# A change to a kernel

A Trainium2 kernel in raw Bass. Each change is traced through the code before it is run; then its result is given, and at the end why.

## The inputs

From the reference program:

~~~python
kernel_name = 'mk_metaformer_d4_conv_nchw128_r2_08458f'
~~~

The reference program's inputs, by name, type and shape:

~~~text
x: float32 [4, 64, 128, 128]
L0_conv_qkv_w: float32 [192, 64]
L0_conv_proj_w: float32 [64, 64]
L0_conv_proj_b: float32 [64]
L0_conv_bias_table: float32 [225, 4]
L0_ffn_gate_w: float32 [32, 64]
L0_ffn_gate_b: float32 [32]
L0_ffn_weight1: float32 [32, 65, 256]
L0_ffn_weight2: float32 [32, 257, 64]
L1_conv_gamma: float32 [64]
L1_conv_beta: float32 [64]
L1_conv_w_lbp: float32 [64, 64, 3, 3]
L1_conv_w_1x1: float32 [64, 64, 1, 1]
L1_conv_b_1x1: float32 [64]
L1_ffn_router_w: float32 [64, 8]
L1_ffn_router_b: float32 [8]
L1_ffn_expert_w: float32 [8, 64, 64]
L1_ffn_expert_b: float32 [8, 64]
L2_conv_kernel_td: float32 [64, 1, 9, 64]
L2_conv_kernel_dt: float32 [64, 1, 9, 64]
L2_conv_kernel_lr: float32 [64, 1, 9, 64]
L2_conv_kernel_rl: float32 [64, 1, 9, 64]
L2_ffn_gate_w: float32 [32, 64]
L2_ffn_gate_b: float32 [32]
L2_ffn_weight1: float32 [32, 65, 256]
L2_ffn_weight2: float32 [32, 257, 64]
L3_conv_w_d: float32 [4, 64, 1, 1, 1]
L3_conv_w_u: float32 [4, 64, 1, 3, 3]
L3_conv_w_r: float32 [4, 64, 1, 3, 3]
L3_conv_w_l: float32 [4, 64, 1, 3, 3]
L3_conv_bn_d: float32 [4, 4, 64]
L3_conv_bn_u: float32 [4, 4, 64]
L3_conv_bn_r: float32 [4, 4, 64]
L3_conv_bn_l: float32 [4, 4, 64]
L3_ffn_router_w: float32 [64, 8]
L3_ffn_router_b: float32 [8]
L3_ffn_expert_w: float32 [8, 64, 64]
L3_ffn_expert_b: float32 [8, 64]
~~~

## The kernel

This version passes the check below. Parts that the changes do not touch are left out, as marked.

~~~python
import numpy as np
import concourse.bass as bass
from concourse import mybir
from contextlib import ExitStack
FP32 = mybir.dt.float32
ALU = mybir.AluOpType
ACT = mybir.ActivationFunctionType
AX = mybir.AxisListType
B, C, H, W = 4, 64, 128, 128
S = H * W
class Link:
    def __init__(self, eng, sem):
        self.eng, self.sem, self.base, self.n = eng, sem, 0, 0
# ... lines 14 to 29 left out
class Arena:
# ... lines 31 to 36 left out
    def sb(self, name, shape, dt=FP32):
        return self.ctx.enter_context(self.nc.sbuf_tensor(f"{self.stage}_{name}", shape, dt))
    def ps(self, name, shape, dt=FP32):
        return self.ctx.enter_context(self.nc.psum_tensor(f"{self.stage}_{name}", shape, dt))
    def sem(self, name):
        self.sems.append(self.nc.alloc_semaphore(name=f"{self.stage}_{name}"))
        return self.sems[-1]
def eye(pool, link, m):
    link(pool.memset(m, 0.0))
    link(pool.affine_select(out=m, in_=m, compare_op=ALU.not_equal, fill=1.0, base=0,
                            pattern=[[-1, 128]], channel_multiplier=1))
# ... lines 48 to 69 left out
def stage_window_attention(nc, x, qkv_w, proj_w, proj_b, bias_table, tok):
    WS, NH, SHIFT = 8, 4, 4
    STEP = 4
    NSTEP = W // WS // STEP
    T = STEP * WS * WS
    STRIPS = H // WS
    NX = 4
    SCALE = float(C // NH) ** -0.5
    EPS = 1e-6
    with ExitStack() as ctx:
# ... lines 80 to 96 left out
        bias = a.sb("bias", [128, 2, 2, NH, 64])
        cut = a.sb("cut", [128, 3, 64])
        xs = a.sb("xs", [128, NX, 8, 128])
# ... lines 100 to 102 left out
        qs = a.sb("qs", [128, STEP, 2, 64])
        ks = a.sb("ks", [128, NH, T])
        vs = a.sb("vs", [128, NSTEP, STEP, 128])
# ... lines 106 to 126 left out
        x_in = [a.sem(f"x_in{i}") for i in range(NX)]
# ... lines 128 to 185 left out
        def _(sp):
# ... lines 187 to 200 left out
            def load(bp, i, n, k):
                sp.wait_ge(x1_ready, n + 1)
                for half, r in enumerate(halves(i)):
                    src = x[bass.ds(2 * bp, 2), :, bass.ds(r, 4), :].rearrange("g c h w -> (g c) h w")
# ... lines 205 to 362 left out
        def _(act):
            act.wait_ge(w_turned, 1)
            act.activation(w_cols[:, :, :].rearrange("p m c -> p (m c)"), pL[:, :], ACT.Copy).then_inc(w_ready, 1)
            def save_qk(s, j):
                act.wait_ge(qkv_ready, s + 2)
                act.wait_ge(scores_ready, s + 1)
                for g in range(2):
                    act.activation(qs[:, :, g, :], pQK[:, 0, :].rearrange("p (w q) -> p w q", q=64), ACT.Copy,
                                   scale=gmask[:, g:g + 1])
# ... lines 372 to 386 left out
            def save_proj(u, j, n, par):
# ... lines 388 to 390 left out
                cols = yr[:, par, :, 4 * 8 * j:4 * 8 * j + 32].rearrange("p r (w c) -> p w r c", c=WS)
                act.activation(cols, pO[:, 1, :].rearrange("p (w r c) -> p w r c", w=STEP, r=WS), ACT.Identity,
                               bias=pb[:, 0:1]).then_inc(yr_ready, 1)
# ... lines 394 to 397 left out
            def log(m, half):
                rows = slice(4 * half, 4 * half + 4)
                act.wait_ge(var_ready, 2 * m + half + 1)
                act.activation(sq[:, rows, :].rearrange("p r c -> p (r c)"), pL[:, :], ACT.Ln,
                               bias=eps[:, 0:1]).then_inc(log_ready, 1)
# ... lines 403 to 564 left out
def stage_choice_ffn(nc, stage, tok, gate_w, gate_b, weight1, weight2):
    E, K, HID = 32, 8, 256
    TS = 8
    TILE = 128 * TS
# ... lines 569 to 571 left out
    with ExitStack() as ctx:
# ... lines 573 to 585 left out
        xs = a.sb("xs", [128, B, TS, C])
# ... lines 587 to 592 left out
        at = a.sb("at", [128, K], U32)
# ... lines 594 to 600 left out
        rows = a.sb("rows", [128, K, C])
# ... lines 602 to 620 left out
        pC = a.ps("pC", [128, 512])
# ... lines 622 to 631 left out
        x_in = [a.sem(f"x_in{i}") for i in range(B)]
# ... lines 633 to 648 left out
        rows_in = a.sem("rows_in")
# ... lines 650 to 723 left out
        def _(dve):
# ... lines 725 to 740 left out
            def scale(t, b, n):
# ... lines 742 to 794 left out
        def _(act):
# ... lines 796 to 809 left out
            def save_logits(t, b, n):
# ... lines 811 to 814 left out
                for m in range(2):
                    act.activation(out[:, m, :, :], pG[m][:, :].rearrange("q (j p) -> q j p", p=128), ACT.Identity,
                                   bias=gb[:, 0:1]).then_inc(logits_saved, 1)
# ... lines 818 to 836 left out
        def _(pe):
# ... lines 838 to 846 left out
            def turn(t, b, n):
# ... lines 848 to 887 left out
            for j in range(K):
# ... lines 889 to 892 left out
                for k in range(j, K):
                    m = same_before[:, j % 2, :] if k == j else same[:, j % 2, k, :]
                    ins = pe.matmul(pB[:, k:k + 1], m, ones[:, 0:1], start=(j == 0 and k == 0), stop=(k == j),
                                    skip_group_check=True)
                ins.then_inc(summed, 1)
def stage_conv_bn(nc, tok, gamma, beta, w_lbp, w_1x1, b_1x1):
    TS = 8
    TILE = 128 * TS
    R, P2 = TILE // W, W // 2
# ... lines 902 to 904 left out
    with ExitStack() as ctx:
        a = Arena(nc, ctx, "cb")
        ident = a.sb("ident", [128, 128])
        halves = a.sb("halves", [128, 128])
        ones = a.sb("ones", [1, 128])
        brow = a.sb("brow", [1, 2, C])
        bias = a.sb("bias", [128, 1, 2, C])
# ... lines 912 to 920 left out
        xs = a.sb("xs", [128, B, TS, C])
# ... lines 922 to 931 left out
        pC = [a.ps(f"pC{i}", [128, 512]) for i in range(2)]
# ... lines 933 to 941 left out
        x_in = [a.sem(f"x_in{i}") for i in range(B)]
# ... lines 943 to 960 left out
        conv_ready = a.sem("conv_ready")
# ... lines 962 to 968 left out
        def over_strips(eng, body, link=None, per=0):
# ... lines 970 to 986 left out
        def _(sp):
# ... lines 988 to 990 left out
            for p in range(2):
                part = slice(64 * p, 64 * p + 64)
# ... lines 993 to 1062 left out
        def _(dve):
# ... lines 1064 to 1075 left out
            for m, pi, po, tap in parity_blocks(3, 1):
                rows, cols = slice(64 * pi, 64 * pi + 64), slice(64 * po, 64 * po + 64)
# ... lines 1078 to 1088 left out
            def scale(t, b, n):
# ... lines 1090 to 1114 left out
            def add_relu(b, i, n, par):
                dve.wait_ge(conv_ready, n + 3)
                dve.wait_ge(mixed, n + 1)
                dve.scalar_tensor_tensor(y[:, par, :, :].rearrange("p r w -> p (r w)"), pC[par][:, :], 0.0,
                                         u_flat(b, i), ALU.max, ALU.add).then_inc(y_ready, 1)
            def u_flat(b, i):
                return u[:, :, :, :].rearrange("p b r w -> p (b r w)")[:, bass.ds((b * H + i * R) * P2, R * P2)]
            def add_rest(n, par):
# ... lines 1123 to 1125 left out
                dve.tensor_tensor(h[:, par, :, :].rearrange("p t c -> p (t c)"),
                                  xs[:, par, :, :].rearrange("p t c -> p (t c)"), pY[par][:, :], ALU.add).then_inc(sum_ready, 1)
# ... lines 1128 to 1132 left out
        def _(act):
# ... lines 1134 to 1138 left out
            def root(t, b, n):
                s = st[:, b, 1, :]
                act.wait_ge(var_ready, n + 3)
                act.activation(s, s, ACT.Sqrt, bias=eps[:, 0:1], scale=1.0 / C).then_inc(std_ready, 1)
            def save(t, b, n):
                act.wait_ge(h_turned, n + 5)
                dst = u[:, b, bass.ds(t * R, R), :].rearrange("q r (a j) -> q j r a", j=TS // 2)
# ... lines 1146 to 1149 left out
            act.activation(mv[:, 4:5], pC[1][:, 0:1], ACT.Sqrt, bias=eps[:, 1:2]).then_inc(bn_std, 1)
            act.wait_ge(bn_ready, 1)
            def normalise(b, i, n, par, top, bottom):
                act.wait_ge(conv_ready, n + 1)
# ... lines 1154 to 1159 left out
                src = u[:, b, bass.ds(i * R + r0 - 1, r1 - r0), :]
# ... lines 1161 to 1170 left out
        def _(pe):
# ... lines 1172 to 1177 left out
            pe.transpose(pC[0][:, 0:128], w1_rows[:, :], ident[:, :]).then_inc(w_turned, 1)
# ... lines 1179 to 1183 left out
            pe.sem_inc(conv_ready, 1)
            def turn(t, b, n):
# ... lines 1186 to 1192 left out
            for k in range(2):
                pe.wait_ge(mean_in, k + 1)
                pe.matmul(pC[k][:, 0:1], halves[:, :], mv[:, k:k + 1], start=True, stop=True).then_inc(mean_out, 1)
            def convolve(n, par):
# ... lines 1197 to 1202 left out
                ins.then_inc(conv_ready, 1)
# ... lines 1204 to 1229 left out
def stage_top2_ffn(nc, stage, tok, router_w, router_b, expert_w, expert_b, gate_rows, rows=None, image=None):
    E = 8
    TS = 8
    J = 2 * TS
    TILE = 128 * TS
# ... lines 1235 to 1237 left out
    XR = 6
    HR = 3
    with ExitStack() as ctx:
# ... lines 1241 to 1247 left out
        xs = a.sb("xs", [128, XR, 2, TS, C] if rows is None else [128, TS, C])
# ... lines 1249 to 1278 left out
        x_in = [a.sem(f"x_in{i}") for i in range(XR if rows is None else 1)]
# ... lines 1280 to 1305 left out
        def over_beats(eng, body, link=None, per=0):
# ... lines 1307 to 1318 left out
        def tokens(m):
            return tok[m * 2 * TILE:(m + 1) * 2 * TILE, :].rearrange("(a p j) c -> p a (j c)", a=2, j=TS)
# ... lines 1321 to 1332 left out
        def _(sp):
# ... lines 1334 to 1342 left out
            def load(m):
                since(sp, out_ready, 2 * (m - XR) + 2)
                sp.dma_start(xs[:, m % XR, :, :, :].rearrange("p a j c -> p a (j c)"),
                             tokens(m)).then_inc(x_in[m % XR], 16)
            def load_columns(t):
                since(sp, joined, t)
                sp.dma_start(xs[:, :, :].rearrange("p t c -> p (t c)"), tokens_of_columns(t)).then_inc(x_in[0], 16)
# ... lines 1350 to 1353 left out
            def spread_gates(m, i):
                sp.wait_ge(g_out[m % 2], 16 * (m // 2 + 1))
                for q in range(4):
                    since(sp, mixed, 8 * (m - 1) + 4 * i + q + 1)
                    src = gate_rows[m, 2 * q:2 * q + 2, 1024 * i:1024 * i + 1024]
                    sp.dma_start(z[:, i, q, :], src.partition_broadcast(C)).then_inc(g_in[i][q], 16)
            def store(m):
                if rows is None:
                    sp.wait_ge(y_ready, 2 * m + 2)
                    sp.dma_start(tokens(m), y[:, m % 2, :, :, :].rearrange("p a j c -> p a (j c)")).then_inc(stored[m % 2], 16)
                elif (m + 1) * J % W == 0:
                    b = m * J // W
                    sp.wait_ge(y_ready, 2 * m + 2)
                    for cs in (slice(16 * i, 16 * i + 16) for i in range(4)):
                        dst = image[b:b + 1, cs, :, :].rearrange("a c (r s) w -> s r (a c) w", s=2)
                        for s in range(2):
                            src = rows[H // 2 * s:H // 2 * (s + 1), cs, b:b + 1, :].rearrange("p c a w -> p c (a w)")
                            sp.dma_start(dst[s], src).then_inc(stored[0], 16)
# ... lines 1372 to 1404 left out
        def _(pool):
# ... lines 1406 to 1411 left out
            if rows is not None:
                def join(m):
                    for i in range(2):
                        pool.wait_ge(x_in[0], 32 * m.n + 16 * i + 16)
                        pool.tensor_tensor(x_of(m, i), x_of(m, i), xs[:, :, :], ALU.add).then_inc(joined, 1)
                over_beats(pool, join)
        @block.vector
        def _(dve):
# ... lines 1420 to 1427 left out
            def stats(m):
                if rows is None:
                    dve.wait_ge(x_in[m.k], m.q * 16 + 16)
# ... lines 1431 to 1441 left out
                dve.tensor_tensor(var, var, rest, ALU.add).then_inc(var_ready, 1)
# ... lines 1443 to 1501 left out
        def _(act):
            act.wait_ge(const_ready, 1)
            def root(m):
                act.wait_ge(var_ready, m.n + 1)
                act.activation(mom[:, 2, :], mom[:, 2, :], ACT.Sqrt, bias=eps[:, 0:1], scale=1.0 / C).then_inc(std_ready, 1)
            def normalise(m, i):
# ... lines 1508 to 1510 left out
                for j in range(TS):
                    at = slice(TS * i + j, TS * i + j + 1)
                    ins = act.activation(h[:, i, j, 0:C - 1, :], bcast(x[:, j, 0:C - 1], C - 1, 2), ACT.Identity,
                                         bias=nm[:, m.k % 2, at], scale=sd[:, m.k % 2, at])
# ... lines 1515 to 1582 left out
        def _(pe):
            pe.wait_ge(const_ready, 1)
            pe.wait_ge(b_in, 16 * 2)
            def turn(m, i):
# ... lines 1587 to 1658 left out
def stage_sweeps(nc, tok, kernels):
    TS = 8
    TILE = 128 * TS
    R, P2 = TILE // W, W // 2
# ... lines 1663 to 1670 left out
    with ExitStack() as ctx:
# ... lines 1672 to 1678 left out
        xs = a.sb("xs", [128, B, TS, C])
# ... lines 1680 to 1688 left out
        pC = [a.ps(f"pC{i}", [128, 512]) for i in range(2)]
# ... lines 1690 to 1697 left out
        x_in = [a.sem(f"x_in{i}") for i in range(B)]
# ... lines 1699 to 1709 left out
        conv_ready = [a.sem(f"conv_ready{c}") for c in range(2)]
# ... lines 1711 to 1713 left out
        put_back = a.sem("put_back")
# ... lines 1715 to 1728 left out
        def over_steps(eng, sweep, body):
            g0 = sweep * STEPS
            par0 = FIRST[sweep]
            def at(t, k):
# ... lines 1733 to 1735 left out
            with eng.Fori(0, (STEPS - 1) // 2) as t:
                for k in (1, 2):
                    body(at(t, k), g0 + 2 * t + k, (par0 + k) % 2)
            body(at(STEPS // 2, 1), g0 + STEPS, (par0 + STEPS) % 2)
        FIRST = [0, 1, 0, 1]
        def block_rows(c, w0):
            v = tok[2 * c * S:(2 * c + 2) * S, :].rearrange("(q m w) c -> q m w c", m=2, w=W)
            return v[:, :, bass.ds(w0, BL), :]
        def exchange(n, half, odd):
            b, q = n // (CHUNKS // B), n % (CHUNKS // B)
            v = y[64 * half:64 * half + 64, bass.ds(b, 1), bass.ds(16 * q, 16), :]
            return v.rearrange("p a (r m) w -> p m (a r) w", m=2)[:, odd, :, :]
        def over_chunks(eng, body):
            with eng.Fori(0, CHUNKS // 2) as t:
                for k in range(2):
                    body(2 * t + k, k)
        def over_blocks(eng, body):
            body(0, 0, True)
            with eng.Fori(0, NB // 2 - 1) as t:
# ... lines 1755 to 1758 left out
        def _(sp):
# ... lines 1760 to 1764 left out
            with sp.Fori(0, NT) as t:
                for b in range(B):
                    sp.wait_ge(centered, B * t + b + 1)
                    sp.dma_start(xs[:, b, :, :], tok[bass.ds(b * S + t * TILE, TILE), :].rearrange(
                        "(p j) c -> p j c", j=TS)).then_inc(x_in[b], 16)
# ... lines 1770 to 1780 left out
            with sp.Fori(0, NB // 2 - 1) as t:
# ... lines 1782 to 1792 left out
        def _(pool):
            link = Link(pool, pool_done)
            for s in (var_ready, put_back, u_saved):
# ... lines 1796 to 1810 left out
            def center(t, b, n):
                pool.wait_ge(mean_ready, n + 1)
                pool.wait_ge(h_turned, n + 1)
                pool.tensor_tensor(h[:, b, :, :], xs[:, b, :, :], bcast(st[:, b, 0, :], TS), ALU.subtract).then_inc(centered, 1)
# ... lines 1815 to 1821 left out
        def _(dve):
            link = Link(dve, dve_done)
            dve.wait_ge(const_ready, 1)
            for s in range(4):
# ... lines 1826 to 1833 left out
                for m, pi, po, tap in parity_blocks(KW, KW // 2):
                    rows, cols = slice(64 * pi, 64 * pi + 64), slice(64 * po, 64 * po + 64)
                    ins = dve.tensor_copy(wc[rows, s, m + 2, cols], k_tap[rows, tap, :])
                ins.then_inc(k_ready, 1)
                dve.wait_ge(k_ready, s + 1)
            def total(t, b, n):
                dve.wait_ge(x_in[b], 16 * (t + 1))
                dve.tensor_reduce(st[:, b, 0, :], xs[:, b, :, :], AX.X, ALU.add).then_inc(total_ready, 1)
# ... lines 1842 to 1844 left out
            def variance(t, b, n):
                dve.wait_ge(squared, n + 1)
                dve.tensor_reduce(st[:, b, 1, :], sq[:, b % 2, :, :], AX.X, ALU.add).then_inc(var_ready, 1)
            def scale(t, b, n):
# ... lines 1849 to 1854 left out
            pipelined(dve, NT, [(total, 3), (variance, 1), (mean, 3), (scale, 0)])
            def make(sweep, c, i, g, par, r=None):
                dve.wait_ge(conv_ready[c], g)
# ... lines 1858 to 1861 left out
                dve.scalar_tensor_tensor(row[par][c][:, :, PAD:PAD + P2],
                                         pC[c][:, 0:2 * P2].rearrange("p (b w) -> p b w", b=2), 0.0,
                                         line(sweep, c, i), ALU.max, ALU.add).then_inc(row_ready[c], 1)
            dve.wait_ge(u_saved, B * NT + 2)
            for sweep in range(3):
                if sweep != 1:
                    for c in range(2):
                        if sweep == 2:
                            dve.wait_ge(put_back, CHUNKS + 1)
# ... lines 1871 to 1873 left out
                if sweep == 1:
                    for c in range(2):
                        dve.wait_ge(saved[c], 2 * STEPS + 2)
                    def move(n, k):
                        dve.wait_ge(taken, n + 1)
                        lo = exchange(n, 0, 1)
                        dve.tensor_copy(exchange(n, 1, 0), lo).then_inc(moved, 1)
# ... lines 1881 to 1883 left out
            def add(c, r, s, buf):
                dve.wait_ge(turned[c], r + 1)
                dve.tensor_tensor(xw[:, buf, c, :, BL - 1 - s, :], xw[:, buf, c, :, BL - 1 - s, :],
                                  pT[c][:, 0:128].rearrange("q (m c) -> q m c", m=2), ALU.add).then_inc(added[c], 1)
            def last(i, buf, first):
                pair0 = i * (-BL // 2) + (NB - 1) * (BL // 2)
                dve.wait_ge(w_loaded[buf], 64 * ((i - buf) // 2 + 1))
                for s in range(BL + 1):
# ... lines 1892 to 1894 left out
                    if s > 0:
                        for c in range(2):
                            add(c, BL * i + s - 1, s - 1, buf)
            over_blocks(dve, last)
        @block.scalar
        def _(act):
# ... lines 1901 to 1905 left out
            def root(t, b, n):
                s = st[:, b, 1, :]
                act.wait_ge(var_ready, n + 3)
                act.activation(s, s, ACT.Sqrt, bias=eps[:, 0:1], scale=1.0 / C).then_inc(std_ready, 1)
            def save(t, b, n):
                act.wait_ge(h_turned, n + 5)
                dst = y[:, b, bass.ds(t * R, R), :].rearrange("q r (a j) -> q j r a", j=TS // 2)
                act.activation(dst, pH[b % 2][:, :].rearrange("q (j r a) -> q j r a", j=TS // 2, r=R),
# ... lines 1914 to 1918 left out
            for sweep in range(3):
                firsts = 2 if sweep == 2 else 1
                over_steps(act, sweep, lambda i, g, par: [save_row(sweep, c, i, g, par, firsts) for c in range(2)])
                if sweep == 1:
                    for c in range(2):
                        act.wait_ge(saved[c], 2 * STEPS + 2)
                    def take(n, k):
                        act.wait_ge(put_back, n)
                        act.activation(swap[:, k, :, :], exchange(n, 1, 0), ACT.Copy).then_inc(taken, 1)
                    def put(n, k):
                        act.wait_ge(moved, n + 1)
                        act.activation(exchange(n, 0, 1), swap[:, k, :, :], ACT.Copy).then_inc(put_back, 1)
                    act.activation(swap[:, 0, :, :], exchange(0, 1, 0), ACT.Copy).then_inc(taken, 1)
                    with act.Fori(0, CHUNKS // 2 - 1) as t:
# ... lines 1933 to 1949 left out
        def _(pe):
# ... lines 1951 to 1964 left out
            def turn(t, b, n):
# ... lines 1966 to 1971 left out
            pipelined(pe, NT, [(turn, 0)])
            def conv(sweep, c, g, par, firsts):
                pe.wait_ge(row_ready[c], g - 1 + firsts)
                for m in range(5):
                    ins = pe.matmul(pC[c][:, 0:2 * P2], wc[:, sweep, m, :], row[1 - par][c][:, :, m:m + P2],
                                    start=(m == 0), stop=(m == 4))
                ins.then_inc(conv_ready[c], 1)
# ... lines 1979 to 1986 left out
            def last(i, buf, first):
# ... lines 1988 to 1991 left out
                    if s > 0:
                        for c in range(2):
                            turn_out(c, BL * i + s - 1, (FIRST[3] + s - 1) % 2)
# ... lines 1995 to 2005 stand in the diff
    SC, BI, NP = 0, 4 * IT, 8 * IT
    ITS = 4 * IT
    GROUPS = C // NC
    with ExitStack() as ctx:
        a = Arena(nc, ctx, "sp")
# ... lines 2011 to 2030 stand in the diff
        pC = [a.ps(f"pC{i}", [128, 512]) for i in range(NC)]
        pool_done = a.sem("pool_done")
        dve_done = a.sem("dve_done")
# ... lines 2034 to 2042 left out
        x_in = [a.sem(f"x_in{i}") for i in range(B)]
        total_ready = a.sem("total_ready")
        mean_ready = a.sem("mean_ready")
        inverted = a.sem("inverted")
        centered = a.sem("centered")
        squared = a.sem("squared")
# ... lines 2049 to 2084 stand in the diff
                sp.dma_start(taps[:, d, :, :], w_dirs[d].rearrange("i c a k m -> c i (a k m)")).then_inc(taps_in, 16)
            for d in range(4):
                sp.dma_start(raw_bn[:, d, :, :, :].rearrange("p i k c -> p (i k c)"),
                             bns[d].rearrange("i k c -> (i k c)").partition_broadcast(128)).then_inc(p_in, 16)
            sp.dma_start(raw_d[:, :, :].rearrange("p i c -> p (i c)"),
                         w_d.rearrange("i c a k m -> (i c a k m)").partition_broadcast(128)).then_inc(p_in, 16)
            sp.wait_ge(vs_ready, 1)
            sp.dma_start(windows.rearrange("v c k m -> c v (k m)"),
                         vs[:, :, :, :, :].rearrange("c d i k m -> c (d i) (k m)")).then_inc(v_out, 16)
# ... lines 2094 to 2102 stand in the diff
                        at = ((j * (C + 1) + NC * g) * 4 + q) * 2 * R + row
                        src = bass.AP(windows.tensor, at, [[1, hi - lo], [2 * R, 4 * NC], [1, R]])
                        sp.dma_start(hankel[R * q + lo:R * q + hi, slot, :].rearrange("p (k m) -> p k m", m=R),
                                     src).then_inc(band_in[slot], 16)
# ... lines 2107 to 2130 stand in the diff
                                        base=-c0 - k, pattern=[[-1, c1 - c0]], channel_multiplier=1))
            for i, s in enumerate(SHIFTS):
                for c0 in (0, R):
                    set_diagonal(roll[:, i, :], c0, c0 + R - s // 2, s // 2)
                    set_diagonal(roll[:, i, :], c0 + R - s // 2, c0 + R, s // 2 - R)
# ... lines 2136 to 2139 left out
            def center(t, b, n):
                pool.wait_ge(mean_ready, n + 1)
                pool.wait_ge(y_ready, n + 1)
                pool.tensor_tensor(h[:, b, :, :], xs[:, b, :, :], bcast(st[:, b, 0, :], TS),
# ... lines 2144 to 2162 stand in the diff
            dve.wait_ge(vs_clear, 1)
# ... lines 2164 to 2177 stand in the diff
            bias_v = par[:, :, BI:NP].rearrange("p c (d i) -> p d i c", d=4)
            gam, bet, mean, var = (raw_bn[:, :, :, k, :] for k in range(4))
            dve.wait_ge(bn_std, 1)
            link(dve.reciprocal(var, var))
            link(dve.tensor_tensor(gam, gam, var, ALU.mult))
            link(dve.tensor_tensor(mean, mean, gam, ALU.mult))
            link(dve.tensor_tensor(bet, bet, mean, ALU.subtract))
            link(dve.tensor_scalar(bias_v, bet, 2.0, None, ALU.mult))
# ... lines 2186 to 2192 stand in the diff
                dve.tensor_scalar(st[:, b, 0, :], st[:, b, 0, :], 1.0 / C, None, ALU.mult).then_inc(mean_ready, 1)
            def variance(t, b, n):
                dve.wait_ge(squared, n + 1)
                dve.tensor_reduce(st[:, b, 1, :], sq[:, b % 2, :, :], AX.X, ALU.add).then_inc(var_ready, 1)
            def scale(t, b, n):
                s = st[:, b, 1, :]
                dve.wait_ge(std_ready, n + 1)
                dve.reciprocal(s, s).then_inc(inverted, 1)
                dve.wait_ge(inverted, n + 1)
                dve.tensor_tensor(columns(n, b, t), h[:, b, :, :], bcast(s, TS), ALU.mult).then_inc(y_ready, 1)
# ... lines 2203 to 2227 stand in the diff
            act.wait_ge(const_ready, 1)
            act.wait_ge(p_in, 16 * 5)
            var = raw_bn[:, :, :, 3, :]
            act.activation(var, var, ACT.Sqrt, bias=eps[:, 1:2]).then_inc(bn_std, 1)
# ... lines 2232 to 2235 left out
            def root(t, b, n):
                s = st[:, b, 1, :]
                act.wait_ge(var_ready, n + 3)
                act.activation(s, s, ACT.Sqrt, bias=eps[:, 0:1], scale=1.0 / C).then_inc(std_ready, 1)
# ... lines 2240 to 2323 stand in the diff
    gate_rows = nc.dram_tensor("gate_rows", (32, 8, 2048), FP32, kind="Internal").ap()
    stage_window_attention(nc, p["x"], p["L0_conv_qkv_w"], p["L0_conv_proj_w"], p["L0_conv_proj_b"],
                           p["L0_conv_bias_table"], tok)
    stage_choice_ffn(nc, "c0", tok, *(p["L0_ffn_" + n] for n in ("gate_w", "gate_b", "weight1", "weight2")))
    stage_conv_bn(nc, tok, *(p["L1_conv_" + n] for n in ("gamma", "beta", "w_lbp", "w_1x1", "b_1x1")))
    stage_top2_ffn(nc, "t1", tok, *(p["L1_ffn_" + n] for n in ("router_w", "router_b", "expert_w", "expert_b")), gate_rows)
    stage_sweeps(nc, tok, [p["L2_conv_kernel_" + n] for n in ("td", "dt", "lr", "rl")])
    stage_choice_ffn(nc, "c2", tok, *(p["L2_ffn_" + n] for n in ("gate_w", "gate_b", "weight1", "weight2")))
    windows = nc.dram_tensor("windows", (12, C + 1, 4, H), FP32, kind="Internal").ap()
    with nc.sbuf_tensor("passes", [128, C, B, W], FP32) as passes:
        stage_spread(nc, tok, p["L3_conv_w_d"], [p["L3_conv_w_" + n] for n in "url"],
                     [p["L3_conv_bn_" + n] for n in "durl"], passes, windows)
        stage_top2_ffn(nc, "t3", tok, *(p["L3_ffn_" + n] for n in ("router_w", "router_b", "expert_w", "expert_b")), gate_rows,
# ... lines 2337 to 2352 left out
~~~

## The check

Each version is built for the chip and then run in the instruction-level simulator with its race detector on. The run must end, and the outputs must be finite and agree with the reference within bounds. A version can fail by a data race, a semaphore race, a deadlock, NaN or inf, wrong values, a read of memory that it has not written, or a refusal by the build. The simulator fills memory that was never written with NaN and refuses most reads of bytes that still belong to an earlier tile.

## Change 1, to the kernel above

~~~diff
--- before.py
+++ after.py
@@ -1995,11 +1995,11 @@
             over_blocks(pe, last)
 def stage_spread(nc, tok, w_d, w_dirs, bns, y, windows):
     IT = 4
-    NC = 4
+    NC = 8
     TS = 8
     NT = W // TS
     NV = 3 * IT
-    SLOTS = 3
+    LOADS, BANDS = 2, 3
     R = H // 2
     EPS_LN, EPS_BN = 1e-6, 1e-3
     SHIFTS = [H // 2 ** (IT - i) for i in range(IT)]
@@ -2011,20 +2011,18 @@
         eps = a.sb("eps", [128, 2])
         par = a.sb("par", [128, C, NP])
         roll = a.sb("roll", [128, IT, 128])
-        work = a.sb("work", [128, 6144])
-        bands = a.sb("bands", [128, 2 * SLOTS * NC * 4 * R])
-        wrap = a.sb("wrap", [128, NC, 2, 128])
-        half = a.sb("half", [128, 2])
+        work = a.sb("work", [128, 12 * 512])
+        bands = a.sb("bands", [128, LOADS * NC * 4 * R + BANDS * NC * 3 * R])
+        side = a.sb("side", [128, 2, 512])
         taps = a.sb("taps", [C, 3, IT, 9])
         st = a.sb("st", [128, B, 2, TS])
         xs = work[:, 0:2048].rearrange("p (n t c) -> p n t c", n=B, t=TS)
         h = work[:, 2048:4096].rearrange("p (n t c) -> p n t c", n=B, t=TS)
         sq = work[:, 4096:5120].rearrange("p (n t c) -> p n t c", n=2, t=TS)
-        x = [work[:, 2048 * k:2048 * k + 2048].rearrange("p (q n) -> p q n", q=NC) for k in range(2)]
-        rel = work[:, 4096:6144].rearrange("p (q n) -> p q n", q=NC)
-        hankel, band = (bands[:, SLOTS * NC * 4 * R * k:SLOTS * NC * 4 * R * (k + 1)].rearrange(
-            "p (s n) -> p s n", s=SLOTS) for k in range(2))
-        vs = bands[0:C + 1, :].rearrange("c (d i k m) -> c d i k m", d=3, i=IT, k=4)
+        x = work[:, :].rearrange("p (k n) -> p k n", k=12)
+        hankel = bands[:, 0:LOADS * NC * 4 * R].rearrange("p (s n) -> p s n", s=LOADS)
+        band = bands[:, LOADS * NC * 4 * R:].rearrange("p (s q k m) -> p s q k m", s=BANDS, q=NC, k=3)
+        vs = bands[0:C + 1, 0:3 * IT * 4 * 2 * R].rearrange("c (d i k m) -> c d i k m", d=3, i=IT, k=4)
         raw = y[:, :, :, :].rearrange("p c b w -> p (c b w)")
         raw_bn = raw[:, 0:16 * IT * C].rearrange("p (d i k c) -> p d i k c", d=4, i=IT, k=4)
         raw_d = raw[:, 16 * IT * C:17 * IT * C].rearrange("p (i c) -> p i c", i=IT)
@@ -2049,36 +2047,43 @@
         var_ready = a.sem("var_ready")
         std_ready = a.sem("std_ready")
         y_ready = a.sem("y_ready")
-        band_in = [a.sem(f"band_in{i}") for i in range(SLOTS)]
-        turn_due = a.sem("turn_due")
-        band_ready = [a.sem(f"band_ready{i}") for i in range(SLOTS)]
+        band_in = [a.sem(f"band_in{i}") for i in range(LOADS)]
+        band_ready = a.sem("band_ready")
+        y_done = a.sem("y_done")
         x_ready = [a.sem(f"x_ready{i}") for i in range(NC)]
         conv_ready = [a.sem(f"conv_ready{i}") for i in range(NC)]
         relu_ready = [a.sem(f"relu_ready{i}") for i in range(NC)]
+        round_done = [a.sem(f"round_done{i}") for i in range(NC // 2)]
         block = ctx.enter_context(nc.Block())
-        def tokens(b, t):
-            v = tok[b * S:b * S + S, :].rearrange("(r s w) c -> s r w c", r=R, s=2)
-            return v[:, :, bass.ds(t * TS, TS), :].rearrange("s r t c -> s r (t c)")
+        def tokens(b, t, q):
+            v = tok[b * S:b * S + S, :].rearrange("(r x) c -> r x c", r=R)
+            return v[:, bass.ds(16 * t, 16), :].rearrange("r (i q w) c -> q r i (w c)", q=2, w=2)[q]
         def columns(n, b, t):
             v = y[:, :, bass.ds(b, 1), bass.ds(TS * t, TS)]
             return v.rearrange("p c a w -> p (a w) c")
         def channel(g, q):
-            return y[:, bass.ds(NC * g + q, 1), :, :].rearrange("p a b w -> p (a b w)")
+            return y[:, NC * g + q, :, :].rearrange("p b w -> p (b w)")
+        def place(i, q):
+            return x[:, (q, q, 8 + q if q < 4 else q - 4, 4 + q)[i // IT], :]
         def x_before(g, i, q):
-            return channel(g, q) if i == 0 else x[(i // IT) % 2][:, q, :]
+            return channel(g, q) if i == 0 else place(i, q)
+        def swapped(i, q):
+            return i >= IT and q % 2 == 1
+        def aside(i, q):
+            return swapped(i, q) and q % 4 == 1
         def row_parts(j):
             return [(0, R)] if j >= IT else [(0, R - SHIFTS[j] // 2), (R - SHIFTS[j] // 2, R)]
-        def bands_before(slot, j):
-            return 16 * sum(2 * len(row_parts(k)) for k in range(j) if k % SLOTS == slot)
-        def spans(j, step):
+        def loads_before(slot, j):
+            return 16 * sum(2 * len(row_parts(k)) for k in range(j) if k % LOADS == slot)
+        def spans(j, step, around=False):
             n = (32, 16, 8)[j // IT]
             s = (0, SHIFTS[j % IT] // 8, -(SHIFTS[j % IT] // 16))[j // IT]
-            lo, hi = max(0, -step), min(n, n - step)
-            cut = n - (step + s) % n if (step + s) % n else n
-            if (step + s) < 0 and -(step + s) < n:
-                cut = -(step + s)
+            lo, hi = (0, n) if around else (max(0, -step), min(n, n - step))
+            turn = (step + s) % n
+            cut = n - turn if turn else n
             parts = [(p, e) for p, e in ((lo, min(hi, cut)), (max(lo, cut), hi)) if p < e]
-            return n, [(p, e, (p + step + s) % n) for p, e in parts]
+            return [(p, e, (p + turn) % n) for p, e in parts]
+        halves = (slice(0, R), slice(R, 128))
         @block.sync
         def _(sp):
             for d in range(3):
@@ -2094,9 +2099,11 @@
             with sp.Fori(0, NT) as t:
                 for b in range(B):
                     sp.wait_ge(centered, B * t + b + 1)
-                    sp.dma_start(xs[:, b, :, :].rearrange("p t c -> p (t c)"), tokens(b, t)).then_inc(x_in[b], 16)
+                    for q in range(2):
+                        sp.dma_start(xs[halves[q], b, :, :].rearrange("p (i w) c -> p i (w c)", w=2),
+                                     tokens(b, t, q)).then_inc(x_in[b], 16)
             def load_band(g, j):
-                slot = j % SLOTS
+                slot = j % LOADS
                 for q in range(2):
                     for lo, hi in row_parts(j):
                         row = (lo + (SHIFTS[j] // 2 if j < IT else 0)) % R
@@ -2107,24 +2114,15 @@
             sp.wait_ge(v_out, 16)
             for g in range(GROUPS):
                 for j in range(NV):
-                    if NV * g + j >= SLOTS:
-                        sp.wait_ge(band_ready[j % SLOTS], (NV * g + j) // SLOTS)
+                    if NV * g + j >= LOADS:
+                        sp.wait_ge(band_ready, NV * g + j - LOADS + 1)
                     load_band(g, j)
         @block.gpsimd
         def _(pool):
             link = Link(pool, pool_done)
-            for s in relu_ready:
-                pool.sem_inc(s, 1)
-            for s in x_ready:
-                pool.sem_inc(s, 1)
-            for s in conv_ready:
-                pool.sem_inc(s, SLOTS)
             pool.memset(eps[:, 0:1], EPS_LN)
             pool.memset(eps[:, 1:2], EPS_BN)
             pool.memset(bands[0:C + 1, :], 0.0).then_inc(vs_clear, 1)
-            link(pool.memset(half[:, :], 0.0))
-            for k in range(2):
-                link(pool.memset(half[R * k:R * k + R, k:k + 1], 1.0))
             link(pool.memset(roll[:, :, :], 0.0))
             def set_diagonal(m, c0, c1, k):
                 link(pool.affine_select(out=m[:, c0:c1], in_=m[:, c0:c1], compare_op=ALU.not_equal, fill=1.0,
@@ -2144,19 +2142,34 @@
                                    ALU.subtract).then_inc(centered, 1)
             pipelined(pool, NT, [(center, 3)])
             def turn_over(g, j):
-                slot, n = j % SLOTS, 4 * R if j == 2 * IT else 3 * R
-                pool.wait_ge(band_in[slot], g * bands_before(slot, NV) + bands_before(slot, j + 1))
+                pool.wait_ge(band_in[j % LOADS], g * loads_before(j % LOADS, NV) + loads_before(j % LOADS, j + 1))
+                last = NV * g + j - BANDS
+                if last >= 0:
+                    for q in range(NC - 4, NC):
+                        pool.wait_ge(conv_ready[q], 2 * (ITS * (last // NV) + IT + last % NV + 1))
+                src = hankel[:, j % LOADS, :].rearrange("p (q n) -> p q n", q=NC)[:, :, 0:3 * R]
+                dst = band[:, (NV * g + j) % BANDS, :, :, :].rearrange("p q k m -> p q (k m)")
+                pool.tensor_copy(dst, src[:, :, ::-1]).then_inc(band_ready, 1)
+            def put_back(g, q):
+                pool.wait_ge(x_ready[q], ITS * (g + 1))
+                src = place(ITS - 1, q).rearrange("p (b s m k) -> p s b m k", b=B, s=2, m=8)
+                dst = channel(g, q).rearrange("p (b m s k) -> p s b m k", b=B, s=2, m=8)
+                for here in range(2):
+                    for there in range(2):
+                        ins = pool.tensor_copy(dst[halves[there], here], src[halves[here], there])
+                        if here == 0 or there == 0:
+                            link(ins)
+                ins.then_inc(y_done, 1)
+                pool.wait_ge(y_done, NC * g + q + 1)
+            for j in range(BANDS):
+                turn_over(0, j)
+            for g in range(GROUPS):
+                for j in range(BANDS, NV):
+                    turn_over(g, j)
                 for q in range(NC):
-                    pool.wait_ge(conv_ready[q], ITS * g + j + 1 + (IT if j >= SLOTS else 0))
-                pool.sem_inc(turn_due, 1)
-                src, dst = (v[:, slot, :].rearrange("p (q n) -> p q n", q=NC) for v in (hankel, band))
-                if j == 2 * IT:
-                    for k, m in enumerate((slice(128, 256), slice(0, 128))):
-                        pool.tensor_scalar(wrap[:, :, k, :], src[:, :, m][:, :, ::-1], half[:, k:k + 1], None, ALU.mult)
-                pool.tensor_copy(dst[:, :, 0:n], src[:, :, 0:n][:, :, ::-1]).then_inc(band_ready[slot], 1)
-            with pool.Fori(0, GROUPS) as g:
-                for j in range(NV):
-                    turn_over(g, j)
+                    put_back(g, q)
+                    if g < GROUPS - 1 and q in (3, 5, 7):
+                        turn_over(g + 1, (q - 3) // 2)
         @block.vector
         def _(dve):
             link = Link(dve, dve_done)
@@ -2164,14 +2177,11 @@
             dve.wait_ge(taps_in, 16 * 3)
             for d in range(3):
                 dil = (1, 2, 4)[d]
-                i0 = 1 if d == 2 else 0
                 for kh in range(3):
                     at = R - 1 + dil * (kh - 1)
                     w = taps[:, d, :, 3 * kh:3 * kh + 3]
-                    dve.tensor_copy(vs[0:C, d, i0:IT, 0:3, at], w[:, i0:IT, :])
-                    ins = dve.tensor_copy(vs[0:C, d, i0:IT, 3, at], w[:, i0:IT, 0])
-                    if d == 2:
-                        ins = dve.tensor_copy(vs[0:C, d, 0, 1:4, at], w[:, 0, :])
+                    dve.tensor_copy(vs[0:C, d, 0:IT, 0:3, at], w[:, 0:IT, :])
+                    ins = dve.tensor_copy(vs[0:C, d, 0:IT, 3, at], w[:, 0:IT, 0])
             ins.then_inc(vs_ready, 1)
             dve.wait_ge(p_in, 16 * 5)
             scale_v = par[:, :, SC:BI].rearrange("p c (d i) -> p d i c", d=4)
@@ -2186,7 +2196,7 @@
             link(dve.tensor_scalar(scale_v, gam, 2.0, None, ALU.mult))
             dve.tensor_tensor(scale_v[:, 0, :, :], scale_v[:, 0, :, :], raw_d, ALU.mult).then_inc(par_ready, 1)
             def total(t, b, n):
-                dve.wait_ge(x_in[b], 16 * (t + 1))
+                dve.wait_ge(x_in[b], 32 * (t + 1))
                 dve.tensor_reduce(st[:, b, 0, :], xs[:, b, :, :], AX.X, ALU.add).then_inc(total_ready, 1)
             def mean(t, b, n):
                 dve.wait_ge(total_ready, n + 1)
@@ -2203,25 +2213,31 @@
             pipelined(dve, NT, [(total, 3), (variance, 1), (mean, 3), (scale, 0)])
             dve.wait_ge(y_ready, B * NT + 4)
             def add(g, i, q):
-                old, new = x_before(g, i, q), x[((i + 1) // IT) % 2][:, q, :] if i < ITS - 1 else channel(g, q)
-                if i % IT < IT - 1:
-                    return dve.tensor_tensor(new, old, rel[:, q, :], ALU.add)
-                was = {IT - 1: "p (b m s k) -> p s b k m", 2 * IT - 1: "p (b k m s) -> p s b k m",
-                       3 * IT - 1: "p (b k m s) -> p s b k m", 4 * IT - 1: "p (b s k m) -> p s b k m"}[i]
-                now = {IT - 1: "p (b s k m) -> p s b k m", 2 * IT - 1: "p (b s k m) -> p s b k m",
-                       3 * IT - 1: "p (b s k m) -> p s b k m", 4 * IT - 1: "p (b m s k) -> p s b k m"}[i]
-                groups, low = {IT - 1: (B, 2), 2 * IT - 1: (2 * B, 2), 3 * IT - 1: (2 * B, 4), 4 * IT - 1: (B, 8)}[i]
-                src, inc = (v.rearrange(was, b=groups, s=2, k=low) for v in (old, rel[:, q, :]))
-                dst = new.rearrange(now, b=groups, s=2, k=low)
-                for here in range(2):
-                    for there in range(2):
-                        p, o = slice(R * here, R * here + R), slice(R * there, R * there + R)
-                        ins = dve.tensor_tensor(dst[o, here], src[p, there], inc[p, there], ALU.add)
-                return ins
-            with dve.Fori(0, GROUPS) as g:
+                old, new = x_before(g, i, q), place(min(i + 1, ITS - 1), q)
+                rel = side[:, q // 4, :] if aside(i, q) else pC[q][:, :]
+                crossed = swapped(i, q) and not aside(i, q)
+                if i in (2 * IT - 1, 3 * IT - 1):
+                    lanes, low = ((16, 2), (8, 4))[i // IT - 1]
+                    src, inc = (v.rearrange("p (b m s k) -> p s b m k", b=2 * B, s=2, m=lanes) for v in (old, rel))
+                    dst = new.rearrange("p (b m s k) -> p s b m k", b=2 * B, s=2, m=lanes)
+                    for here in range(2):
+                        beside = halves[1 - here] if crossed else halves[here]
+                        for there in range(2):
+                            ins = dve.tensor_tensor(dst[halves[there], here], src[halves[here], there], inc[beside, there], ALU.add)
+                    return ins
+                if crossed:
+                    for here in range(2):
+                        ins = dve.tensor_tensor(new[halves[here], :], old[halves[here], :], rel[halves[1 - here], :], ALU.add)
+                    return ins
+                return dve.tensor_tensor(new, old, rel, ALU.add)
+            for g in range(GROUPS):
                 for i in range(ITS):
                     for q in range(NC):
-                        dve.wait_ge(relu_ready[q], ITS * g + i + 2)
+                        dve.wait_ge(relu_ready[q], ITS * g + i + 1)
+                        if g > 0 and i == 0 and q >= 4:
+                            dve.wait_ge(y_done, NC * (g - 1) + q - 4 + 1)
+                        if g > 0 and i == 2 * IT - 1 and q < 4:
+                            dve.wait_ge(y_done, NC * (g - 1) + q + 4 + 1)
                         add(g, i, q).then_inc(x_ready[q], 1)
         @block.scalar
         def _(act):
@@ -2240,84 +2256,77 @@
             pipelined(act, NT, [(root, 1), (square, 2)])
             act.wait_ge(y_ready, B * NT + 4)
             act.wait_ge(par_ready, 1)
+            def relu(g, i, q, out, rows_out, rows_in):
+                c = NC * g + q
+                return act.activation(out[rows_out, :], pC[q][rows_in, :], ACT.Relu, bias=par[rows_in, c, BI + i:BI + i + 1],
+                                      scale=par[rows_in, c, SC + i:SC + i + 1])
             for g in range(GROUPS):
                 for i in range(ITS):
                     for q in range(NC):
-                        act.wait_ge(conv_ready[q], ITS * g + i + 1 + SLOTS)
-                        if i == 0:
-                            act.wait_ge(x_ready[q], ITS * g + 1)
-                        c = NC * g + q
-                        act.activation(rel[:, q, :], pC[q][:, :], ACT.Relu, bias=par[:, c, BI + i:BI + i + 1],
-                                       scale=par[:, c, SC + i:SC + i + 1]).then_inc(relu_ready[q], 1)
+                        act.wait_ge(conv_ready[q], 2 * (ITS * g + i + 1))
+                        if aside(i, q):
+                            relu(g, i, q, side[:, q // 4, :], halves[0], halves[1])
+                            ins = relu(g, i, q, side[:, q // 4, :], halves[1], halves[0])
+                        else:
+                            ins = relu(g, i, q, pC[q], slice(0, 128), slice(0, 128))
+                        ins.then_inc(relu_ready[q], 1)
         @block.tensor
         def _(pe):
             pe.wait_ge(const_ready, 1)
             pe.wait_ge(y_ready, B * NT + 4)
-            def band_of(q, j):
-                return band[:, j % SLOTS, 4 * R * q:4 * R * (q + 1)]
-            def product(q, j, v, rows, to, weights, part, **flags):
-                n, (lo, hi, at) = part
-                out = pC[q][to, :].rearrange("p (a n) -> p a n", n=n)
-                cols = v[rows, :].rearrange("p (a n) -> p a n", n=n)
-                return pe.matmul(out[:, :, lo:hi], band_of(q, j)[rows, weights], cols[:, :, at:at + hi - lo],
-                                 skip_group_check=True, **flags)
-            whole, low, high = slice(0, 128), slice(0, R), slice(R, 128)
-            def ready(g, i, q):
+            MINUS, MIDDLE, PLUS = range(3)
+            AT = ((2, 1, 0), (0, 2, 1))
+            def rounds(i):
+                if i == 3 * IT:
+                    back = spans(i - IT, -1, True)
+                    here = [(0, 8, 0)]
+                    return [[(0, 1, MIDDLE, here), (1, 0, MIDDLE, back)],
+                            [(0, 0, PLUS, here), (1, 1, PLUS, [(0, 7, 0)])],
+                            [(0, 0, MINUS, [(1, 8, 0)]), (1, 1, MINUS, back)]]
                 j = i - IT
-                pe.wait_ge(x_ready[q], ITS * g + i + 1)
-                pe.wait_ge(band_ready[j % SLOTS], NV // SLOTS * g + j // SLOTS + 1)
-            def centre(g, i, q):
+                return [[(0, 0, MIDDLE, spans(j, 0)), (1, 1, MIDDLE, spans(j, 0))],
+                        [(0, 1, MINUS, spans(j, 0)), (1, 0, PLUS, spans(j, 0))],
+                        [(0, 1, PLUS, spans(j, 1)), (1, 0, MINUS, spans(j, -1))]]
+            def one_round(g, i, pair, r):
                 j = i - IT
-                n, parts = spans(j, 0)
-                for k, part in enumerate(parts):
-                    product(q, j, x[(i // IT) % 2][:, q, :], whole, whole, slice(R, 3 * R), (n, part), start=(k == 0), stop=False)
-            def edge(i, q, step):
-                j = i - IT
-                rows, to = (high, low) if step < 0 else (low, high)
-                n, parts = spans(j, step)
-                last = []
-                for k, part in enumerate(parts):
-                    last.append((j, x[(i // IT) % 2][:, q, :], rows, to, slice(0, R), (n, part)))
-                return last
-            def conv_pair(g, i, qs):
-                for q in qs:
-                    ready(g, i, q)
-                    centre(g, i, q)
-                for steps in ((-1, 1), (1, -1)):
-                    lists = [edge(i, q, d) for q, d in zip(qs, steps)]
-                    most = max(len(v) for v in lists)
-                    for k in range(most):
-                        for q, d, v in zip(qs, steps, lists):
-                            if k < len(v):
-                                final = steps == (1, -1) and k == len(v) - 1
-                                ins = product(q, *v[k], start=False, stop=final)
-                                if final:
-                                    ins.then_inc(conv_ready[q], 1)
-            def conv_across(g, i, q):
-                j, v = i - IT, x[(i // IT) % 2][:, q, :].rearrange("p (a n) -> p a n", n=8)
-                out, m = pC[q][:, :].rearrange("p (a n) -> p a n", n=8), band_of(q, j)
-                ready(g, i, q)
-                pe.matmul(out[:, :, 0:7], m[:, 0:128], v[:, :, 0:7], start=True, stop=False, skip_group_check=True)
-                pe.matmul(out[:, :, 1:8], m[:, 128:256], v[:, :, 0:7], start=False, stop=False, skip_group_check=True)
-                pe.matmul(out[:, :, 7:8], wrap[:, q, 0, :], v[:, :, 7:8], start=False, stop=False, skip_group_check=True)
-                pe.matmul(out[:, :, 0:1], wrap[:, q, 1, :], v[:, :, 7:8], start=False, stop=True,
-                          skip_group_check=True).then_inc(conv_ready[q], 1)
-            with pe.Fori(0, GROUPS) as g:
+                low = (2, 4, 8)[j // IT]
+                for q in (2 * pair, 2 * pair + 1):
+                    if r == 0:
+                        pe.wait_ge(x_ready[q], ITS * g + i)
+                if r == 0:
+                    pe.wait_ge(band_ready, NV * g + j + 1)
+                else:
+                    pe.wait_ge(round_done[pair], 8 * (NV * g + j) + 4 * r)
+                turns = []
+                for q in (2 * pair, 2 * pair + 1):
+                    v = place(i, q).rearrange("p (a m) -> p a m", m=R)
+                    out = pC[q][:, :].rearrange("p (a m) -> p a m", m=R)
+                    for k, to, tap, parts in rounds(i)[r]:
+                        to = 1 - to if swapped(i, q) else to
+                        turns.append((q, k, to, tap, parts, v, out))
+                for n in range(2):
+                    for q, k, to, tap, parts, v, out in turns:
+                        if n < len(parts):
+                            lo, hi, at = parts[n]
+                            ins = pe.matmul(out[halves[to], :, low * lo:low * hi],
+                                            band[halves[k], (NV * g + j) % BANDS, q, AT[k][tap], :],
+                                            v[halves[k], :, low * at:low * (at + hi - lo)],
+                                            start=(r == 0 and n == 0), stop=(r == 2 and n == len(parts) - 1),
+                                            skip_group_check=True)
+                            if n == len(parts) - 1:
+                                ins.then_inc(conv_ready[q] if r == 2 else round_done[pair], 1)
+            for g in range(GROUPS):
                 for i in range(IT):
                     for q in range(NC):
-                        if i == 0:
-                            pe.wait_ge(relu_ready[q], ITS * g + 1)
-                        else:
-                            pe.wait_ge(x_ready[q], ITS * g + i + 1)
+                        if ITS * g + i > 0:
+                            pe.wait_ge(x_ready[q], ITS * g + i)
                         pe.matmul(pC[q][:, :], roll[:, i, :], x_before(g, i, q), start=True,
-                                  stop=True).then_inc(conv_ready[q], 1)
+                                  stop=True).then_inc(conv_ready[q], 2)
                 for i in range(IT, ITS):
-                    if i == 3 * IT:
-                        for q in range(NC):
-                            conv_across(g, i, q)
-                    else:
-                        for k in range(0, NC, 2):
-                            conv_pair(g, i, (k, k + 1))
+                    for pair in (0, 2):
+                        for r in range(3):
+                            for p in (pair, pair + 1):
+                                one_round(g, i, p, r)
 def build_program(nc, p, out):
     PICKS = 4 * 32 * 8
     tok = nc.dram_tensor("tokens", (B * S + PICKS, C), FP32, kind="Internal").ap()
~~~

### Trace

1. Hunks in order.
- Constants: `NC` 4→8, `SLOTS` becomes `LOADS, BANDS = 2, 3`. `GROUPS` becomes 8, and `pC` becomes 8 tensors.
- Buffers: `bands` resized, `wrap`/`half` removed, `side` added, `x` is 12 slots of 512 over `work`.
- Semaphores and helpers: `band_ready` single, `y_done` and `round_done` new. `tokens`, `place`, `swapped`, `aside` and `spans` are new or changed.
- sync: two DMAs per `xs` slot; loads wait on `band_ready`.
- gpsimd: preloads removed, `turn_over` changed, `put_back` added.
- vector: `vs` fill uniform, `x_in` count 32, `add` rewritten.
- scalar: relu in place in PSUM, or into `side`.
- tensor: three rounds of 64x64 products.

2. Space. In bytes per partition: `passes` 64·4·128·4 = 131072, `work` 24576, `bands` (4096+4608)·4 = 34816, `side` 4096, `par` 8192, `roll` 2048, `taps` 432, `st` 256, `eps` 8. The sum is 205496, against about 208 KiB usable. PSUM has 8 tensors of one 2 KiB bank each, exactly 8 banks. Both fit.

3. Token layout. With x = 16t+4i+2q+w, q (column bit 1) selects the partition half, and the free index is 8t+2i+w. Each DMA moves [64, 4, 128] on both sides. Two DMAs give 32 per trip, and `total` waits `32 * (t + 1)`. The free axis is (row bit 0, w6..w2, w0). The roll moves r by s//2 within each half, so it still holds. At i=3 no regroup is needed, since column bit 1 is already on the partitions.

4. Regroups. At i=7, (b 8, m 16, s 2, k 2) swaps the partition bit w1 with w2, leaving w1,w0 as the low 4. At i=11, (8, 8, 2, 4) swaps w2 with w3, low 8. These match `low = (2, 4, 8)` and n = 32, 16, 8. `put_back` swaps w3 with row bit 0: source (b s m k), destination (b m s k), giving partition (row bit, r) and free w6..w0. That is the old final layout.

5. Taps. The lower half of hankel holds taps 0,1,2, and the upper half, one window later, 1,2,0 (k=3 is filled with tap 0). Reversal makes the band 2,1,0 below and 0,2,1 above. `AT[0]=(2,1,0)` finds tap 0 at 2, tap 1 at 1, tap 2 at 0. `AT[1]=(0,2,1)` finds tap 0 at 0, tap 1 at 2, tap 2 at 1. Correct. For g=7, q=1 the last window row is 56·4+1+31 = 256, channel 64, k 0: inside `(12, C + 1, 4, H)`, and zero from the memset.

6. Spans. j=0, step 1: turn 1, cut 31, part (0,31,1). Step -1: turn 31, cut 1, part (1,32,0). At i=12 the shift is -8. Middle reads w-8: 0→1 on the same top, 1→0 on top-1 with wrap, parts (0,1,7),(1,8,0). Plus reads w, barred for half 1 at top 7: `[(0, 7, 0)]`. Minus reads w-16, barred for half 0 at top 0: `[(1, 8, 0)]`; half 1 wraps. All agree.

7. Do rounds collide? In a round each q sends its two row halves to opposite output halves; odd q is swapped, so the four products use four array tiles. The two row tiles in one bank write different quadrants. The Trainium skill's PSUM page measures the error per bank × quadrant, though it also quotes a vendor warning about the whole bank. Between rounds 0 and 1 the row half feeding a quadrant changes, and `pe.wait_ge(round_done[pair], 8 * (NV * g + j) + 4 * r)` intervenes. Each of rounds 0 and 1 gives 4 increments, so 8n+4 and 8n+8 are exact.

8. Accumulation. `start=(r == 0 and n == 0)` fires once per output half and clears only its quadrants. A second part has disjoint columns, finds clear bits and overwrites. Round 0 covers all columns, also at i=12.

9. Counts without preloads. `conv_ready[q]` gains 2 from a roll, or 1+1 from the last parts of round 2. ACT waits 2 at first, 32 at g=0,i=15, 256 last. DVE waits `ITS * g + i + 1`; PE waits `x_ready` at 16g+i, skipped at zero. Consistent. A compute increment of 2 departs from the quick rule of 1; a refusal is not shown by the printed lines.

10. Relu and add. ACT writes fp32 into its own bank, then DVE reads it after `relu_ready`; PE rewrites after `x_ready`. `side` is rewritten only after the following convolution, hence after DVE read it. Crossed adds take one SBUF and one PSUM input; aside adds take two SBUF inputs with the same start half. Legal, and no quadrant-hang case. Bias and scale use `rows_in`, matching the input, and are broadcast values.

11. Slots. At i=7, q=0..3 move to 8..11, then q=4..7 write 0..3, already read by the preceding DVE adds, whose PE reads ended before relu. DVE is a strict FIFO queue. At i=11, q=0..3 take 4..7 (vacated) and q=4..7 take 8..11 after `add(11, q-4)`. Next group, i=0, q=4 writes slot 4, finished channel 0: wait 8(g-1)+1. At i=7, q=0 writes slot 8, old channel 4: wait 8(g-1)+5. Both match `y_done`.

12. Band slots. `turn_over` n reuses slot n%3, waiting on q 4..7 only. Are reads by q 0..3 still live? PE issues pairs 0,1 before 2,3 in each step, and the skill's TensorE page says matmuls complete in program order, so `conv_ready[7]` covers them. Hankel reload waits n-1 turns, so load n-2 has been consumed. `vs` overlaps band bytes, but `v_out` precedes loads and `band_in` precedes copies.

13. Deadlock. Pool in g needs step n-3 for turn n. `put_back(g, 0..3)` needs only group g; then `turn_over(g+1, 0)` needs j=9 of g. DVE in g+1, i=0, q=4 needs `put_back(g,0)`, which comes earlier on Pool. No cycle appears.

14. Pool copies. Crossing from one half to the other can pass between Q7 cores; the three non-final copies go through `link`, and the last is followed by the `y_done` wait. The Trainium skill does not state whether a Pool copy may change start partition.

15. Weighing. No fault was found. The riskiest access is the DVE write of slots 4..11 beside Pool's `put_back` reads, closed by `dve.wait_ge(y_done, NC * (g - 1) + q + 4 + 1)` and its sibling. Residual doubt rests on the partial `conv_ready` wait, the increment of 2 and the bank sharing. The forecast is a pass.

Verdict before the run: it passes the check (chance of passing: 80 in 100).

### Result

The version failed with a data race.

~~~text
RaceCondition: Single-core race (core 0)
WRITE(sp_work) without proper synchronization with prior op READ(sp_work) which is DVE instruction #5863, but this WRITE is only synchronized with DVE instructions through #5862.
Prior Instruction I-18036 : DVE TensorTensor wait:S[sp_relu_ready0]>=8 out=[dt.float32@sp_work_set+4096:[[6144, 64], [4, 128], [1, 2]]] in=[dt.float32@sp_work_set:[[6144, 64], [4, 128], [1, 2]], dt.float32@sp_pC0_set:[[512, 64], [4, 128], [1, 2]]] op=AluOpType.add 
Current Instruction I-18056 : DVE TensorTensor wait:S[sp_relu_ready4]>=8 out=[dt.float32@sp_work_set:[[6144, 64], [4, 128], [1, 2]]] in=[dt.float32@sp_work_set+2048:[[6144, 64], [4, 128], [1, 2]], dt.float32@sp_pC4_set:[[512, 64], [4, 128], [1, 2]]] op=AluOpType.add 
~~~

## Trying a fix

The message names two DVE adds of group 0 at i=7, since relu_ready waits for 8. The prior one, q=0, reads `work` at 0 and writes 4096, slot 8. The current one, q=4, reads 2048 and writes slot 0. The new `place` lets q=4..7 take slots that `add(g, i, q - 4)` has just read. The wait on relu_ready4 proves the adds only through i=6, hence #5862. Step 11 relied on the FIFO queue, which does not order that read before this write. At i=11 the same slip occurs: q=4..7 write slots 8..11, just read by q=0..3. A repair must wait for the completion of the add of q-4, which `x_ready[q - 4]` counts as ITS*g+i+1. A wait before `add` covers both steps and keeps the slot layout.

~~~diff
--- before.py
+++ after.py
@@ -2239,4 +2239,6 @@
                         if g > 0 and i == 2 * IT - 1 and q < 4:
                             dve.wait_ge(y_done, NC * (g - 1) + q + 4 + 1)
+                        if i in (2 * IT - 1, 3 * IT - 1) and q >= 4:
+                            dve.wait_ge(x_ready[q - 4], ITS * g + i + 1)
                         add(g, i, q).then_inc(x_ready[q], 1)
         @block.scalar
~~~

Each wait is met by the add issued four channels earlier, so DVE cannot block itself. The counts are 16g+8 and 16g+12, and the next increment of that semaphore follows the wait. Other slot reuse is ordered through PE and ACT or through `y_done`. No space is added. The run stopped in group 0, so a second fault in `put_back`, the step i=12 or the partial `conv_ready` wait could still show. A pass is the likelier outcome. Chance of passing: 82 in 100.

The patched version passed the check.

The pass confirms that the added wait supplies the missing order at i=7, and no second fault showed in the simulator; the patched version was not run on a chip. It cures the fault with two uses of real ordering and keeps the slot layout. The run does not show that i=11 alone needs its wait. DVE gives up starting these adds before the add of q-4 completes. The printed code shows no further place to mend.

## Why change 1 failed

The deciding rule: queue order on DVE, as the message shows, does not order a write after an earlier read; a semaphore wait that proves that read complete, or an explicit drain, must. The kernel before the change gave each q its own columns in two alternating buffers, so channel q's own relu, conv and x_ready chain covered every reuse.

The Trainium skill's PSUM page gives VectorE a strict FIFO queue, and its VectorE page measures a stale read only for a read after a write with no DVE op between. Here a read precedes the write with fifteen DVE adds between. The run shows that the checker refuses this order; it does not show whether a chip would go wrong.

The trace in hindsight. Step 11 found the very pair, "q=4..7 write 0..3, already read by the preceding DVE adds", and closed it with "DVE is a strict FIFO queue". Issue order was taken for completion order. What had to be counted is printed: the tensor engine waits for `x_ready[q]` at `ITS * g + i`, one short of the value that the add of the same step gives. Code elsewhere on DVE, such as `dve.wait_ge(inverted, n + 1)` behind its own reciprocal, shows that same-engine waits are used here.

Step 15 named the wrong riskiest access: the DVE writes beside Pool's `put_back` had their `y_done` waits, and the DVE-to-DVE reuse had none. Its residual doubts, the `conv_ready` wait on q 4..7, the increment of 2 and two row tiles in one bank, also stand in the patched version, whose pass clears them for the build and the simulator only. The space sum of step 2 recounts correctly for the buffers it lists.

To carry over. When a change lets one channel's result overwrite a slot that another channel on the same engine has just read, look for a wait before the write that proves that read complete, either directly or through a chain of waits over other engines, and count the semaphore values along it. Queue order on DVE does not satisfy this checker.
